# Order of the late items in the shared step schedule: the first query projection, the token sum and the spacing of the base taps

A Trainium2 kernel in raw Bass, reviewed for correctness before it was run.

## The reference

~~~python
import numpy as np
import jax
import jax.numpy as jnp
def _softmax(x, axis=-1):
    return jax.nn.softmax(x, axis=axis)
def _gelu(x):
    return jax.nn.gelu(x, approximate=True)
def _silu(x):
    return jax.nn.silu(x)
def _sigmoid(x):
    return jax.nn.sigmoid(x)
def _layernorm(x, axis=-1, eps=1e-05):
    m = jnp.mean(x, axis=axis, keepdims=True)
    v = jnp.var(x, axis=axis, keepdims=True)
    return (x - m) / jnp.sqrt(v + eps)
def _scatter_add(tgt, idx, src, axis=0):
    return tgt.at[idx].add(src)
def _segment_sum(src, seg, n):
    return jax.ops.segment_sum(src, seg, n)
kernel_name = 'mk_metaformer_d1_conv_nchw512_r2_c18b30'
def setup_inputs(seed: int=0):
    np.random.seed(seed)
    _w = jnp.asarray
    def _rec_inputs():
        import jax
        import jax.numpy as jnp
        _gk = jax.random.key(seed)
        x = -0.0003929 + 0.9999 * jax.random.normal(jax.random.fold_in(_gk, 1), (8, 256, 32, 32), jnp.float32)
        return x
    x = _rec_inputs()
    def _L0_conv_setup():
        import jax, jax.numpy as jnp
        import numpy as np
        DIM = 8
        EPS_ATT = 1e-15
        BN_EPS = 1e-05
        def conv2d(x, w, groups=1, padding=0):
            return jax.lax.conv_general_dilated(x, w, window_strides=(1, 1), padding=[(padding, padding), (padding, padding)], dimension_numbers=('NCHW', 'OIHW', 'NCHW'), feature_group_count=groups)
        key = jax.random.key(seed)
        ks = jax.random.split(key, 8)
        B, C, H, W = (8, 256, 32, 32)
        TD = 256
        s = lambda k, shape, fan: jax.random.normal(k, shape, jnp.float32) * (1.0 / np.sqrt(fan))
        return {'x': jax.random.normal(ks[0], (B, C, H, W), jnp.float32), 'qkv_w': s(ks[1], (3 * TD, C, 1, 1), C), 'agg_dw_w': s(ks[2], (3 * TD, 1, 5, 5), 25), 'agg_pw_w': s(ks[3], (3 * TD, 3 * TD // (3 * 32), 1, 1), 8), 'proj_w': s(ks[4], (C, 2 * TD, 1, 1), 2 * TD), 'bn_gamma': jnp.ones((C,), jnp.float32), 'bn_beta': jnp.zeros((C,), jnp.float32), 'bn_mean': jax.random.normal(ks[5], (C,), jnp.float32) * 0.1, 'bn_var': jax.random.uniform(ks[6], (C,), jnp.float32, 0.5, 1.5)}
    _L0_conv_all = _L0_conv_setup()
    _L0_conv_in = {k: v for k, v in _L0_conv_all.items() if k in ('qkv_w', 'agg_dw_w', 'agg_pw_w', 'proj_w', 'bn_gamma', 'bn_beta', 'bn_mean', 'bn_var')}
    del _L0_conv_all
    def _L0_ffn_setup():
        import jax, jax.numpy as jnp
        import numpy as np
        N_CONST = 6
        PARTITIONS_OF_6 = [(6,), (5, 1), (4, 2), (4, 1, 1), (3, 3), (3, 2, 1), (3, 1, 1, 1), (2, 2, 2), (2, 2, 1, 1), (2, 1, 1, 1, 1), (1, 1, 1, 1, 1, 1)]
        N_EXPERTS = 6
        TOP_K = 2
        def _partition_weights():
            w = np.zeros((len(PARTITIONS_OF_6), N_EXPERTS), dtype=np.float32)
            for i, partition in enumerate(PARTITIONS_OF_6):
                for j, part in enumerate(partition):
                    if j < N_EXPERTS:
                        w[i, j] = part / N_CONST
            return jnp.asarray(w)
        key = jax.random.key(seed)
        ks = jax.random.split(key, 6)
        B, S, D, F, E, P = (32, 1024, 256, 341, 6, 11)
        scale_in = 1.0 / np.sqrt(D)
        scale_hid = 1.0 / np.sqrt(F)
        return {'x': jax.random.normal(ks[0], (B, S, D), dtype=jnp.float32), 'router_w': jax.random.normal(ks[1], (P, D), dtype=jnp.float32) * scale_in, 'W1': jax.random.normal(ks[2], (E, D, F), dtype=jnp.float32) * scale_in, 'b1': jax.random.normal(ks[3], (E, F), dtype=jnp.float32) * 0.01, 'W2': jax.random.normal(ks[4], (E, F, D), dtype=jnp.float32) * scale_hid, 'b2': jax.random.normal(ks[5], (E, D), dtype=jnp.float32) * 0.01}
    _L0_ffn_all = _L0_ffn_setup()
    _L0_ffn_in = {k: v for k, v in _L0_ffn_all.items() if k in ('router_w', 'W1', 'b1', 'W2', 'b2')}
    del _L0_ffn_all
    return {'x': x, 'L0_conv_qkv_w': _L0_conv_in['qkv_w'], 'L0_conv_agg_dw_w': _L0_conv_in['agg_dw_w'], 'L0_conv_agg_pw_w': _L0_conv_in['agg_pw_w'], 'L0_conv_proj_w': _L0_conv_in['proj_w'], 'L0_conv_bn_gamma': _L0_conv_in['bn_gamma'], 'L0_conv_bn_beta': _L0_conv_in['bn_beta'], 'L0_conv_bn_mean': _L0_conv_in['bn_mean'], 'L0_conv_bn_var': _L0_conv_in['bn_var'], 'L0_ffn_router_w': _L0_ffn_in['router_w'], 'L0_ffn_W1': _L0_ffn_in['W1'], 'L0_ffn_b1': _L0_ffn_in['b1'], 'L0_ffn_W2': _L0_ffn_in['W2'], 'L0_ffn_b2': _L0_ffn_in['b2']}
def reference(x, L0_conv_qkv_w, L0_conv_agg_dw_w, L0_conv_agg_pw_w, L0_conv_proj_w, L0_conv_bn_gamma, L0_conv_bn_beta, L0_conv_bn_mean, L0_conv_bn_var, L0_ffn_router_w, L0_ffn_W1, L0_ffn_b1, L0_ffn_W2, L0_ffn_b2):
    import jax
    import jax.numpy as jnp
    def _L0_conv_ref(x, qkv_w, agg_dw_w, agg_pw_w, proj_w, bn_gamma, bn_beta, bn_mean, bn_var):
        import jax, jax.numpy as jnp
        import numpy as np
        DIM = 8
        EPS_ATT = 1e-15
        BN_EPS = 1e-05
        def conv2d(x, w, groups=1, padding=0):
            return jax.lax.conv_general_dilated(x, w, window_strides=(1, 1), padding=[(padding, padding), (padding, padding)], dimension_numbers=('NCHW', 'OIHW', 'NCHW'), feature_group_count=groups)
        B, _, H, W = x.shape
        qkv = conv2d(x, qkv_w)
        dw_groups = agg_dw_w.shape[0]
        pw_groups = qkv.shape[1] // agg_pw_w.shape[1]
        agg = conv2d(qkv, agg_dw_w, groups=dw_groups, padding=2)
        agg = conv2d(agg, agg_pw_w, groups=pw_groups)
        ms = jnp.concatenate([qkv, agg], axis=1)
        n_h = ms.shape[1] // (3 * DIM)
        t = ms.reshape(B, n_h, 3 * DIM, H * W).transpose(0, 1, 3, 2)
        q = jax.nn.relu(t[..., :DIM])
        k = jax.nn.relu(t[..., DIM:2 * DIM])
        v = t[..., 2 * DIM:]
        v = jnp.concatenate([v, jnp.ones(v.shape[:-1] + (1,), v.dtype)], axis=-1)
        kv = jnp.einsum('bhnd,bhne->bhde', k, v)
        out = jnp.einsum('bhnd,bhde->bhne', q, kv)
        out = out[..., :-1] / (out[..., -1:] + EPS_ATT)
        out = out.transpose(0, 1, 3, 2).reshape(B, n_h * DIM, H, W)
        out = conv2d(out, proj_w)
        inv = jax.lax.rsqrt(bn_var + BN_EPS) * bn_gamma
        out = out * inv[:, None, None] + (bn_beta - bn_mean * inv)[:, None, None]
        return out
    def _L0_ffn_ref(x, router_w, W1, b1, W2, b2):
        import jax, jax.numpy as jnp
        import numpy as np
        N_CONST = 6
        PARTITIONS_OF_6 = [(6,), (5, 1), (4, 2), (4, 1, 1), (3, 3), (3, 2, 1), (3, 1, 1, 1), (2, 2, 2), (2, 2, 1, 1), (2, 1, 1, 1, 1), (1, 1, 1, 1, 1, 1)]
        N_EXPERTS = 6
        TOP_K = 2
        def _partition_weights():
            w = np.zeros((len(PARTITIONS_OF_6), N_EXPERTS), dtype=np.float32)
            for i, partition in enumerate(PARTITIONS_OF_6):
                for j, part in enumerate(partition):
                    if j < N_EXPERTS:
                        w[i, j] = part / N_CONST
            return jnp.asarray(w)
        pw = _partition_weights()
        token_repr = x.mean(axis=1)
        logits = token_repr @ router_w.T
        probs = jax.nn.softmax(logits, axis=-1)
        topk_vals, topk_idx = jax.lax.top_k(probs, TOP_K)
        topk_vals = topk_vals / topk_vals.sum(axis=-1, keepdims=True)
        expert_weights = jnp.einsum('bk,bke->be', topk_vals, pw[topk_idx])
        expert_weights = jnp.where(expert_weights > 1e-06, expert_weights, 0.0)
        h = jax.nn.gelu(jnp.einsum('bsd,edf->ebsf', x, W1) + b1[:, None, None, :], approximate=False)
        out_e = jnp.einsum('ebsf,efd->ebsd', h, W2) + b2[:, None, None, :]
        return jnp.einsum('be,ebsd->bsd', expert_weights, out_e)
    def _gn(v, G=32, eps=1e-05):
        B_, C_, H_, W_ = v.shape
        g = v.reshape(B_, G, C_ // G, H_, W_)
        m = jnp.mean(g, axis=(2, 3, 4), keepdims=True)
        s = jnp.var(g, axis=(2, 3, 4), keepdims=True)
        return ((g - m) / jnp.sqrt(s + eps)).reshape(v.shape)
    def _ln_c(v, eps=1e-06):
        m = jnp.mean(v, axis=1, keepdims=True)
        s = jnp.var(v, axis=1, keepdims=True)
        return (v - m) / jnp.sqrt(s + eps)
    def _ln_t(v, eps=1e-05):
        m = jnp.mean(v, axis=-1, keepdims=True)
        s = jnp.var(v, axis=-1, keepdims=True)
        return (v - m) / jnp.sqrt(s + eps)
    def _to_tokens(v):
        B_, C_, H_, W_ = v.shape
        return v.reshape(B_, C_, H_ * W_).transpose(0, 2, 1)
    def _from_tokens(t, like):
        B_, C_, H_, W_ = like.shape
        return t.transpose(0, 2, 1).reshape(B_, C_, H_, W_)
    x = x + _L0_conv_ref(_ln_c(x), L0_conv_qkv_w, L0_conv_agg_dw_w, L0_conv_agg_pw_w, L0_conv_proj_w, L0_conv_bn_gamma, L0_conv_bn_beta, L0_conv_bn_mean, L0_conv_bn_var)
    t = _to_tokens(x)
    t = t + _L0_ffn_ref(_ln_t(t), L0_ffn_router_w, L0_ffn_W1, L0_ffn_b1, L0_ffn_W2, L0_ffn_b2)
    x = _from_tokens(t, x)
    return x
_drawn_inputs = setup_inputs
def setup_inputs(seed=0):
    import zlib
    import numpy as np
    out = dict(_drawn_inputs(seed))
    spreads = {'L0_conv_bn_gamma': (1.0, 0.6), 'L0_conv_bn_beta': (0.0, 0.1)}
    factors = {'L0_conv_bn_var': 17.264, 'L0_ffn_b1': 8.0, 'L0_ffn_b2': 8.0, 'L0_conv_agg_pw_w': 2.971}
    for name, (base, spread) in spreads.items():
        noise = np.random.default_rng([zlib.crc32(name.encode()), seed]).standard_normal(out[name].shape)
        drawn = base * np.exp(spread * noise) if base else spread * noise
        out[name] = jnp.asarray(drawn.astype(out[name].dtype))
    for name, factor in factors.items():
        out[name] = (out[name] * factor).astype(out[name].dtype)
    return out
~~~

## The kernel before

This version passed the check below.

Parts that the change does not touch are left out, as marked.

~~~python
import numpy as np
from contextlib import ExitStack
import concourse.bass as bass
from concourse import mybir
F32 = mybir.dt.float32
F16 = mybir.dt.float16
U32 = mybir.dt.uint32
ALU = mybir.AluOpType
ACT = mybir.ActivationFunctionType
AX_X = mybir.AxisListType.X
P = 128
B, C, HH, WW = 8, 256, 32, 32
T = HH * WW
CT = C // P
QKV = 3 * C
QT = QKV // P
DIM = 8
TAPS = 5
E, F = 6, 341
FT = (E * F + P - 1) // P
NP_ = 11
CH = 512
NCH = T // CH
TT = T // P
HG = P // DIM
RD = P + HG
WB = 2
GB = 4
LAG = 3
X_SCALE, W_SCALE, G_SCALE = 256.0, 64.0, 16.0
LN_C_EPS, LN_T_EPS, ATT_EPS, BN_EPS = 1e-6, 1e-5, 1e-15, 1e-5
CENTER = (TAPS // 2) * TAPS + TAPS // 2
LAST_TAP = CENTER + 1
BASE_TAPS = [CENTER + TAPS, CENTER - TAPS, CENTER - 1, CENTER + 2 * TAPS, CENTER - 2 * TAPS, CENTER - 2]
def base_taps(first, m):
    return (0 if m < 2 else len(BASE_TAPS)) if first else 3
def tap_order(first, pair):
    skip = BASE_TAPS[:base_taps(first, 2 * pair)] + [CENTER, LAST_TAP]
    return [CENTER] + [t for t in range(TAPS * TAPS) if t not in skip] + [LAST_TAP, None]
def tap_ops(first, pair):
    return sum(2 * len(tap_order(first, p)) for p in range(pair))
def schedule(a, d, c, f):
    o = []
    todo = list(range(NCH * FT)) if f else []
    def second(n):
        o.append(("second", n))
        if n % FT == FT - 1:
            o.append(("final", n // FT))
    def ffn(k):
        for _ in range(k):
            if todo:
                n = todo.pop(0)
                o.append(("ffn", n))
                if n > 0:
                    o.append(("gsplit", n - 1))
                if n >= LAG:
                    second(n - LAG)
    def with_base(items):
        for item in items:
            o.append(item)
            o.extend(waiting[:at_a_time])
            del waiting[:at_a_time]
    def qkv(m):
        with_base(("qkv", m, ch) for ch in range(NCH))
    def agg(*ms):
        o.extend(("agg", m, ch) for m in ms for ch in range(NCH))
    first = d and not c
    waiting = [("base", 1, m, i) for m in range(2, QT) for i in range(base_taps(first, m))] if d else []
    at_a_time = 6 if first else 1
    def spread_out(items, every):
        for n, item in enumerate(items):
            o.append(item)
            if n % every == every - 1:
                ffn(1)
    if d:
        qkv(4)
        qkv(5)
    ffn(1)
    if a:
        o.extend([("squares", 0), ("sums", 0)])
    if a and not d:
        o.append(("weights", 0))
    if c:
        agg(4, 5)
        at_a_time = 2
        with_base([("kv", 1, 0), ("kv", 1, 1)])
        at_a_time = 1
        o.append(("mask", 1))
    if a:
        o.append(("stats", 0, 0))
    ffn(1)
    if a:
        o.extend([("stats", 0, 1), ("rnorm", 0)])
    if c:
        spread_out([("att", 1, t) for t in range(TT)], 1)
        o.append(("scale", 1))
    ffn(1)
    if a:
        o.extend([("rbc", 0, ch) for ch in range(NCH)] + [("apply", 0)])
    if a and not d:
        o.append(("weights", 1))
    ffn(1)
    if c:
        o.extend(("back", 1, ch, g) for ch in range(NCH) for g in range(2))
    if a:
        o.extend([("high", 0), ("low", 0)])
    if c:
        with_base(("proj", ch, m) for ch in range(NCH) for m in range(CT))
    if d:
        o.append(("relu_q",))
        spread_out([("tok", t) for t in range(2)], 1)
    if c:
        o.extend([("squares", 1), ("sums", 1)])
    if d:
        spread_out([("tok", t) for t in range(2, TT)], 1)
        with_base([("kv", 0, 0), ("kv", 0, 1)])
        o.append(("mask", 0))
    if c:
        o.extend([("stats", 1, 0), ("rnorm", 1)])
    ffn(1)
    if d:
        spread_out([("att", 0, t) for t in range(TT)], 1)
        o.append(("scale", 0))
    if c:
        o.extend([("rbc", 1, ch) for ch in range(NCH)] + [("apply", 1)])
    ffn(2)
    if d:
        o.extend(("back", 0, ch, g) for ch in range(NCH) for g in range(2))
    if c:
        o.extend([("high", 1), ("low", 1)])
    ffn(1)
    if c:
        o.append(("usum",))
    if a:
        qkv(0)
        qkv(1)
    if c:
        o.append(("logits",))
    ffn(1)
    o.extend(waiting)
    if d:
        agg(0, 1)
    waiting = [("base", 0, m, i) for m in range(2) for i in range(base_taps(not d, m))] if a else []
    ffn(2)
    at_a_time = 2
    if a:
        qkv(2)
    if d:
        with_base(("agg", m, ch) for m in (2, 3) for ch in range(NCH))
    o.extend(waiting)
    if c and not a:
        o.append(("exp",))
    ffn(len(todo))
    if f:
        o.append(("gsplit", NCH * FT - 1))
        second(NCH * FT - LAG)
    for ch in range(NCH):
        if a:
            o.append(("qkv", 3, ch))
        if f:
            second(NCH * FT - LAG + 1 + ch)
    if c and a:
        o.append(("exp",))
    return o
BANKED = ("qkv", "agg", "kv", "stats", "rbc", "att", "back", "proj", "tok", "logits", "ffn")
def fills(order):
    return {it: n for n, it in enumerate([it for it in order if it[0] in BANKED])}
def past(s, k):
    return not isinstance(s, int) or s >= k
def build(nc, x, w_qkv, w_dw, w_pw, w_proj, bn, bn_rows, w_router, w1, b1, w2, b2, parts, out):
    with ExitStack() as ctx:
        def sb(name, shape, dt=F32):
            return ctx.enter_context(nc.sbuf_tensor(name, shape, dt))
        def sem(name):
            return ctx.enter_context(nc.semaphore(name))
        wqh, wql = (sb(n, [P, CT, QKV], F16) for n in ("wqh", "wql"))
        w1h, w1l = (sb(n, [P, CT, FT * P], F16) for n in ("w1h", "w1l"))
        w2h, w2l = (sb(n, [P, FT, C], F16) for n in ("w2h", "w2l"))
        wp = sb("wp", [P, 2 * CT, C])
        pw = sb("pw", [P, QT, P])
        dww = sb("dww", [P, QT, TAPS * TAPS])
        b1s = sb("b1s", [P, FT])
        b2s = sb("b2s", [P, CT, E])
        rws = sb("rws", [P, CT, NP_])
        pws = sb("pws", [P, FT + E, NP_])
        bnc = sb("bnc", [P, 4, CT])
        ident = sb("ident", [P, P])
        blk = sb("blk", [P, P])
        hm = sb("hm", [P, HG])
        mean_w = sb("mean_w", [P, P])
        spread = sb("spread", [P, P])
        iota11 = sb("iota11", [P, NP_])
        pbias = sb("pbias", [P, CT])
        xa = sb("xa", [P, CT, T])
        nrm = sb("nrm", [P, CT, T])
        xh, xl = (sb(n, [P, CT, T], F16) for n in ("xh", "xl"))
        yrs = [sb(f"yr{i}", [P, CT, T]) for i in range(2)]
        ths, tls = ([sb(f"{n}{i}", [P, CT, T], F16) for i in range(2)] for n in ("th", "tl"))
        rb = sb("rb", [P, T])
        qkvs = sb("qkvs", [P, QT, T])
        dwo = sb("dwo", [P, QT, T])
        qr = sb("qr", [P, 2, T])
        kt = sb("kt", [P, TT, 2, P])
        vt = sb("vt", [P, TT, 2, P + 2])
        ac = sb("ac", [P, 2, T])
        kvr = sb("kvr", [P, 2, P + 1])
        kvm = sb("kvm", [P, 2, RD])
        tapb = sb("tapb", [P, 2, T])
        den = sb("den", [P, TT, 2, HG])
        sum_b = sb("sum_b", [P, 2, CH])
        hb = sb("hb", [P, GB, CH])
        gh, gl = (sb(n, [P, GB, CH], F16) for n in ("gh", "gl"))
        st = [sb(f"st{i}", [P, 2, TT]) for i in range(2)]
        sv = [sb(f"sv{i}", [P, 4, TT]) for i in range(2)]
        mhalf = sb("mhalf", [P, TT])
        us = sb("us", [P, CT])
        lg = sb("lg", [P, 16])
        mx = sb("mx", [P, 8])
        ix = sb("ix", [P, 8], U32)
        rt = sb("rt", [P, 16])
        ex = sb("ex", [P, 16])
        wsel = sb("wsel", [P, 2, NP_])
        ewt = sb("ewt", [P, FT + E, NP_])
        ewr = sb("ewr", [P, FT + E])
        ews = [sb(f"ew{i}", [P, FT + E]) for i in range(2)]
        obt = sb("obt", [P, CT, E])
        ewg = [sb(f"ewg{i}", [P, FT + E]) for i in range(2)]
        obs = [sb(f"ob{i}", [P, CT]) for i in range(2)]
        w1r = dwo[:, 0:4, :].rearrange("p (k a) n -> p k (a n)", k=CT)
        wqr = dwo[:, 4:6, :].rearrange("p a n -> p (a n)")[:, 0:CT * QKV].rearrange("p (k n) -> p k n", k=CT)
        w2r = [yr[:].rearrange("p a (t n) -> p (a t) n", n=C) for yr in yrs]
        bnr = qr[:, :, 0:C]
        dacc = ctx.enter_context(nc.psum_tensor("dacc", [P, 2, T], F32))
        acc = ctx.enter_context(nc.psum_tensor("acc", [P, CT, CH], F32))
        wbk = [ctx.enter_context(nc.psum_tensor(f"wbk{i}", [P, CH], F32)) for i in range(WB)]
        wq_loaded = sem("wq_loaded")
        w1_loaded = sem("w1_loaded")
        bn_loaded = sem("bn_loaded")
        w_loaded = sem("w_loaded")
        x_loaded = sem("x_loaded")
        yr_loaded = sem("yr_loaded")
        w2_loaded = sem("w2_loaded")
        out_stored = sem("out_stored")
        mean_made = sem("mean_made")
        consts_made = sem("consts_made")
        setup_pool = sem("setup_pool")
        q_means = sem("q_means")
        w1_means = sem("w1_means")
        q_centred = sem("q_centred")
        w1_centred = sem("w1_centred")
        q_high = sem("q_high")
        w_high = sem("w_high")
        q_split = sem("q_split")
        weights_ready = sem("weights_ready")
        bn_root = sem("bn_root")
        setup_dve = sem("setup_dve")
        bank_filled = sem("bank_filled")
        bank_drained = sem("bank_drained")
        squared = [sem(f"squared{i}") for i in range(2)]
        summed = [sem(f"summed{i}") for i in range(2)]
        ln_chain = [sem(f"ln_chain{i}") for i in range(2)]
        diag_made = [sem(f"diag_made{i}") for i in range(2)]
        normed = [sem(f"normed{i}") for i in range(2)]
        high_made = [sem(f"high_made{i}") for i in range(2)]
        low_made = [sem(f"low_made{i}") for i in range(2)]
        taps = sem("taps")
        tap_scaled = sem("tap_scaled")
        tap_added = sem("tap_added")
        kvm_made = [sem(f"kvm_made{i}") for i in range(2)]
        rden_made = [sem(f"rden_made{i}") for i in range(2)]
        att_scaled = [sem(f"att_scaled{i}") for i in range(2)]
        q_relued = sem("q_relued")
        y_made = sem("y_made")
        u_made = sem("u_made")
        max_made = sem("max_made")
        exp_made = sem("exp_made")
        route = sem("route")
        g_high = sem("g_high")
        g_scaled = sem("g_scaled")
        g_low = sem("g_low")
        summed_up = sem("summed_up")
        acc_drained = sem("acc_drained")
        out_made = sem("out_made")
        ew_chain = sem("ew_chain")
        pool_gate = sem("pool_gate")
        dve_gate = sem("dve_gate")
        SEED = 4
        NB = CT * NCH
        ROUTE = 13
        block = ctx.enter_context(nc.Block())
        KINDS = [(1, 0, 0, 0), (1, 1, 0, 0), (1, 1, 1, 0), (1, 1, 1, 1), (0, 1, 1, 1), (0, 0, 1, 1), (0, 0, 0, 1)]
        FULL = KINDS[3]
        ORD = {k: schedule(*k) for k in KINDS}
        FIL = {k: fills(o) for k, o in ORD.items()}
        NF = {k: len(f) for k, f in FIL.items()}
        assert all(n % WB == 0 for n in NF.values()) and B % 2 == 0
        def tail(kind, s, it):
            before = FULL if kind == FULL and past(s, 4) else KINDS[KINDS.index(kind) - 1]
            return NF[before] - (FIL[before][it] + 1)
        def is_first(j):
            return isinstance(j, int) and j == 0
        def taps_done(j, pair):
            if is_first(j):
                return tap_ops(True, pair)
            return j * tap_ops(False, QT // 2) + (tap_ops(True, QT // 2) - tap_ops(False, QT // 2)
                                                  + tap_ops(False, pair))
        def base_done(j, m):
            def before(first, m):
                return sum(base_taps(first, i) for i in range(m))
            if is_first(j):
                return before(True, m)
            return j * before(False, QT) + (before(True, QT) - before(False, QT) + before(False, m))
        def drained_qkv(kind, s, base, d, m):
            if d == 1 and m < 4:
                return base - tail(kind, s, ("qkv", m, NCH - 1))
            return base + (FIL[kind]["qkv", m, NCH - 1] + 1)
        def clip(tap):
            dy, dx = tap // TAPS - TAPS // 2, tap % TAPS - TAPS // 2
            oy, iy, ny = max(0, -dy), max(0, dy), HH - abs(dy)
            ox, ix, nx = max(0, -dx), max(0, dx), WW - abs(dx)
            return (slice(oy, oy + ny), slice(ox, ox + nx)), (slice(iy, iy + ny), slice(ix, ix + nx))
        def run_steps(eng, step, peeled=4):
            base = 0
            for s in range(peeled):
                step(KINDS[min(s, 3)], s, s % 2, base)
                base += NF[KINDS[min(s, 3)]]
            pairs = (B - 4) // 2
            with eng.Fori(0, pairs) as it:
                step(FULL, it * 2 + peeled, peeled % 2, it * (2 * NF[FULL]) + base)
                step(FULL, it * 2 + (peeled + 1), 1 - peeled % 2, it * (2 * NF[FULL]) + (base + NF[FULL]))
            base += 2 * pairs * NF[FULL]
            for s in range(peeled + 2 * pairs, B + 3):
                kind = KINDS[max(3, 4 + s - B)]
                step(kind, s, s % 2, base)
                base += NF[kind]
        @block.sync
        def _(sp):
            sp.dma_start(wqr, w_qkv.rearrange("(k p) n -> p k n", p=P)).then_inc(wq_loaded, 16)
            sp.dma_start(xa[:], x[0].rearrange("(k p) n -> p k n", p=P)).then_inc(x_loaded, 16)
            sp.dma_start(w1r, w1.rearrange("(k p) n -> p k n", p=P)).then_inc(w1_loaded, 16)
            sp.dma_start(rws[:], w_router.rearrange("(k p) n -> p k n", p=P)).then_inc(w1_loaded, 16)
            sp.dma_start(bnc[:], bn).then_inc(bn_loaded, 16)
            for i in range(2):
                sp.dma_start(bnr[:, i, :], bn_rows[i:i + 1, :].to_broadcast([P, C])).then_inc(bn_loaded, 16)
            sp.dma_start(wp[:], w_proj.rearrange("(k p) n -> p k n", p=P)).then_inc(bn_loaded, 16)
# ... lines 346 to 376 left out
        def _(pe):
# ... lines 378 to 394 left out
            def step(kind, s, par, base):
# ... lines 396 to 400 left out
                for it in ORD[kind]:
# ... lines 402 to 410 left out
                    n += 1
                    if what == "qkv":
                        m, c = it[1:]
                        if m == 0 and c == 0:
# ... lines 415 to 431 left out
                    elif what == "tok":
                        t = it[1]
                        if t == 0:
                            pe.wait_ge(bank_drained, base + (FIL[kind]["qkv", 5, NCH - 1] + 1))
                        for i in range(4):
                            last = nc.tensor.transpose(b[:, i * P:(i + 1) * P], qkvs[:, 2 + i, t * P:(t + 1) * P],
# ... lines 438 to 517 left out
        def _(act):
            act.wait_ge(consts_made, 1)
            act.sem_inc(acc_drained, SEED)
            def step(kind, s, par, base):
# ... lines 522 to 527 left out
                for it in ORD[kind]:
# ... lines 529 to 561 left out
                    if what == "high":
                        L = it[1]
# ... lines 564 to 576 left out
                    if what == "squares":
                        L = it[1]
# ... lines 579 to 620 left out
                    n += 1
                    if what == "qkv":
                        m, c = it[1:]
                        if c == 0 and m % 2 == 0:
# ... lines 625 to 682 left out
        def _(pool):
# ... lines 684 to 756 left out
            def step(kind, s, par, base):
                j = s - 2
                jf = s - 3
                for it in ORD[kind]:
# ... lines 761 to 777 left out
                    elif what == "low":
                        L = it[1]
# ... lines 780 to 782 left out
                    elif what == "apply":
                        L = it[1]
# ... lines 785 to 813 left out
        def _(dve):
# ... lines 815 to 906 left out
            DIVIDE = {44: (2, 1, 0), 47: (2, 1, 1), 104: (1, 0, 0), 107: (1, 0, 1)}
            CARRIED = {8: "max", 16: "route"}
            OWN = {128: "max", 136: "route"}
# ... lines 910 to 978 left out
def kernel(x, L0_conv_qkv_w, L0_conv_agg_dw_w, L0_conv_agg_pw_w, L0_conv_proj_w, L0_conv_bn_gamma, L0_conv_bn_beta,
# ... lines 980 to 1010 left out
    args = [nc.dram_tensor(n, a.shape, F32, kind="ExternalInput").ap() for n, a in arrays.items()]
    out = nc.dram_tensor("out", (B, C, T), F32, kind="ExternalOutput").ap()
# ... lines 1013 to 1016 left out
~~~

## The change

The shared `schedule` fixes the order in which PE, ScalarE and GpSimd walk a pipelined step. The change puts the first query projection tile `qkv(0)` ahead of the token sum `usum`, so that its drained output reaches the depthwise taps of the next image sooner. It also drops the doubled rate at which the next image's base taps are slotted between the `agg` tiles, so that they spread more thinly over that stretch. Wait values still come from the generated order through `fills` and `tail`, and from the counts in `base_done`.

~~~diff
--- before.py
+++ after.py
@@ -128,12 +128,13 @@
         o.extend(("back", 0, ch, g) for ch in range(NCH) for g in range(2))
     if c:
         o.extend([("high", 1), ("low", 1)])
     ffn(1)
+    if a:
+        qkv(0)
     if c:
         o.append(("usum",))
     if a:
-        qkv(0)
         qkv(1)
     if c:
         o.append(("logits",))
     ffn(1)
@@ -141,9 +142,8 @@
     if d:
         agg(0, 1)
     waiting = [("base", 0, m, i) for m in range(2) for i in range(base_taps(not d, m))] if a else []
     ffn(2)
-    at_a_time = 2
     if a:
         qkv(2)
     if d:
         with_base(("agg", m, ch) for m in (2, 3) for ch in range(NCH))
~~~

## The check

The check is the build for the chip, then a run in the instruction-level simulator with its race detector on. The run must end, and the outputs must be finite and agree with the reference within bounds. The ways it can end:

A. it passes
B. a data race: two accesses to the same memory (SBUF, PSUM or DRAM) that nothing orders, a PSUM bank conflict among them
C. a semaphore race: a wait that different increments can meet, or an increment or clear that is not ordered with a wait and can change what the wait sees
D. deadlock or hang: instructions wait on each other for ever, whether the build finds the cycle, the simulator stops, or the run times out
E. NaN or inf turns up in an output or on the way
F. wrong values: finite, but they differ from the reference by more than the check allows
G. a read of memory that was never written or still holds another tile's data, or an access out of bounds
H. the build refuses the kernel: no space, an operand or instruction that the hardware rules do not allow, or a check of the builder such as low-precision accumulation
I. the chip stops the program with an error

## The review, before the run

Only `schedule` changes. The engine bodies are mostly left out, so the question is which engine's program moves and whether any wait value or implied order depended on the old place.

**Bank numbering.** `fills` numbers only kinds in `BANKED`. Neither `usum` nor `base` is in that tuple. The banked sequence in this area was `qkv 0`, `qkv 1`, `logits`, `agg 0`, `agg 1`, `qkv 2`, `agg 2`, `agg 3`, and it still is. Every `FIL`, `NF` and `tail` value is therefore unchanged. The assertion `n % WB == 0` holds as before, PE's sequence of bank fills is the same, and no bank changes owner.

**Hidden movement of base items.** `qkv(m)` runs through `with_base`, so moving `qkv(0)` could drag pending base items ahead of `usum`.
- In a step with `c` and `d`, the list holds 4 tiles × 3 = 12 items. `qkv(4)` and `qkv(5)` release 4, the two `kv` items release 4 at rate 2, and the four `proj` items release 4. The list is empty before `qkv(0)`.
- In kind `(1, 1, 0, 0)` there are 4 × 6 = 24 items, released 6 at a time by the four early `qkv` items. That kind has no `usum`.

Nothing is dragged along.

**Removed `at_a_time = 2`.** The second list has 2 × 3 = 6 items when `d` holds.
- In steady steps the rate is now 1. The four `agg` items release four, and `o.extend(waiting)` emits the last two.
- In kind `(1, 1, 0, 0)` the rate stays 6, so all six follow `("agg", 2, 0)`.
- In `(1, 0, 0, 0)` the list is empty because `base_taps(True, m)` is 0 for m < 2. Without `a` it is empty too.

No item is lost or repeated, and the (m, i) order is the same. `base_done` counts and slot alternation in the two halves of `tapb` therefore still agree. All six still follow `agg(0, 1)`, the last readers of `dwo` tiles 0 and 1, and they still follow `qkv(0)` and `qkv(1)`.

**Deadlock through the base taps.** The last two base items now come after `("agg", 3, 1)`. That tile needs pair 1 of the current image, not the base of the next image. A non-first image has 46 tap operations per pair. The divide for attention half 0 sits at 104 and 107, inside pair 2 (92 to 137). By its placement it should serve `att`/`scale`/`back` of half 0, which precede `qkv(0)`. Pairs 0 and 1 are then already finished when the reordered stretch starts. No cycle appears.

**Deadlock through `usum`.** If ScalarE runs `usum`, it now drains two `qkv 0` banks first. Those need PE's `qkv(0)`, which uses `xh` and `xl`, and the end of the old pair 0 taps. Neither needs `u_made`. `logits` still comes after `usum` and `qkv(1)`. The carried maximum at tap 8 and `exp` at the step's end remain after `logits`. If GpSimd runs `usum`, its own order hardly changes, since by the Trainium skill's PSUM page it cannot touch PSUM and so cannot drain `qkv`.

**Buffer lifetime.** The likely source of `usum` is `nrm` for layer 1. Its next writers are `squares` or `apply` of the following step, far beyond two drains. `us` is read by `logits`, which still follows.

**Tail kinds.** With `a` absent there is no `qkv(0)`, so `usum` stays where it was.

**Shapes and numerics.** No operand, dtype or scale changes. The base taps of each tile keep their order, so rounding is the same.

**Least trusted place.** The elementwise output of `usum`, if it has one, is not visible. SBUF is nearly full, so it probably goes to borrowed memory. If that were `qkvs[:, 0:2]`, dead only until `qkv(0)`, the move would overwrite fresh data. `rb`, `nrm` or `tapb` are the more natural places, and none of them changes state across `qkv(0)`. This is the one suspicion that no visible line closes.

Chances: A 0.90, B 0.03, C 0.01, D 0.03, E 0.005, F 0.02, G 0.003, H 0.001, I 0.001.

Forecast: A

## The result

The version passed the check.

## An earlier try

An earlier version of this change deadlocked:

~~~text
DeadlockException: Deadlock detected!
simulate(): machine quiescent with 61 timeline(s) still parked — deadlock:
  core 0 I-11177: parked on SemWait { wait: SyncWait { sync_type: semaphore, id: 139, ant_name: Some("tap_added"), wait_mode: sem_ge_imm, wait_value: Some(20), wait_reg: None }, receive_overhead_ns: 7 }
  core 0 I-11179: parked on DeviceAcquire { device: Engine { engine: DVE, component: WAIT_STAGE }, role: OTHER, parts: DeviceParts { mask: 65535, mode: 0 } }
  core 0 I-11181: parked on DeviceAcquire { device: Engine { engine: DVE, component: WAIT_STAGE }, role: OTHER, parts: DeviceParts { mask: 65535, mode: 0 } }
  core 0 I-11183: parked on DeviceAcquire { device: Engine { engine: DVE, component: WAIT_STAGE }, role: OTHER, parts: DeviceParts { mask: 65535, mode: 0 } }
  core 0 I-11185: parked on DeviceAcquire { device: Engine { engine: DVE, component: WAIT_STAGE }, role: OTHER, parts: DeviceParts { mask: 65535, mode: 0 } }
  core 0 I-11187: parked on DeviceAcquire { device: Engine { engine: DVE, component: WAIT_STAGE }, role: OTHER, parts: DeviceParts { mask: 65535, mode: 0 } }
[cut]
~~~

From that version to this one:

~~~diff
--- before.py
+++ after.py
@@ -25,19 +25,19 @@
 HG = P // DIM
 RD = P + HG
 WB = 2
 GB = 4
 LAG = 3
 X_SCALE, W_SCALE, G_SCALE = 256.0, 64.0, 16.0
 LN_C_EPS, LN_T_EPS, ATT_EPS, BN_EPS = 1e-6, 1e-5, 1e-15, 1e-5
 CENTER = (TAPS // 2) * TAPS + TAPS // 2
 LAST_TAP = CENTER + 1
-BASE_TAPS = [CENTER + TAPS, CENTER - TAPS, CENTER - 1, CENTER + 2 * TAPS, CENTER - 2 * TAPS]
+BASE_TAPS = [CENTER + TAPS, CENTER - TAPS, CENTER - 1, CENTER + 2 * TAPS, CENTER - 2 * TAPS, CENTER - 2]
 def base_taps(first, m):
     return (0 if m < 2 else len(BASE_TAPS)) if first else 3
 def tap_order(first, pair):
     skip = BASE_TAPS[:base_taps(first, 2 * pair)] + [CENTER, LAST_TAP]
     return [CENTER] + [t for t in range(TAPS * TAPS) if t not in skip] + [LAST_TAP, None]
 def tap_ops(first, pair):
     return sum(2 * len(tap_order(first, p)) for p in range(pair))
 def schedule(a, d, c, f):
     o = []
@@ -123,22 +123,23 @@
         o.append(("scale", 0))
     if c:
         o.extend([("rbc", 1, ch) for ch in range(NCH)] + [("apply", 1)])
     ffn(2)
     if d:
         o.extend(("back", 0, ch, g) for ch in range(NCH) for g in range(2))
     if c:
         o.extend([("high", 1), ("low", 1)])
     ffn(1)
+    if a:
+        qkv(0)
     if c:
         o.append(("usum",))
     if a:
-        qkv(0)
         qkv(1)
     if c:
         o.append(("logits",))
     ffn(1)
     o.extend(waiting)
     if d:
         agg(0, 1)
     waiting = [("base", 0, m, i) for m in range(2) for i in range(base_taps(not d, m))] if a else []
     ffn(2)
~~~

## Which parts matter

Each of these was run through the same check:

- the change without its part at lines 135 to 135 (from `qkv(0)`) of the kernel before: failed with a data race ("PsumBankConflict: PSUM bank conflict (core 0): Activation READ(wbk0) and the earlier PE WRITE(wbk0) both use PSUM bank 6, partitions 0-31, and nothing orders them: the earlier instruction is PE instruction #97 and engine Activation is only synchronized with PE instructions through #86. Two engines may not access one 2048-byte PSUM bank within the same 32-partition quadrant at the same time, reads included and whether or not their bytes overlap (here partitions 0-127 on PE and 0-127 on Activation): the bank is one single-ported RAM per partition and the h")
- the change without its part at lines 145 to 145 (from `at_a_time = 2`) of the kernel before: passed the check

## Why

**Bank numbering.** `fills` numbers only items whose kind is in `BANKED`. `usum` and `base` are not in that tuple. Around the move, the banked order stays `qkv 0`, `qkv 1`, `logits`, so `FIL`, `NF` and `tail` keep their values. A wait on `bank_filled` or `bank_drained` built from them keeps its number.

**What the move touches.** `usum` exists only when `c` holds, and `qkv(0)` only when `a` holds. With B = 8 the move changes the order only in steps 2 to 7. In steps 0 and 1 the list is the same on either side of the move. `usum` still precedes `logits`. The base list of the current image is empty by then: its 12 items leave as 4 at `qkv(4)` and `qkv(5)`, 4 at `("kv", 1, ...)` and 4 at `proj`. So `with_base` inside `qkv(0)` drags nothing along.

**The rate.** The second list has six items in every kind with `a` and `d`. `qkv(2)` also runs through `with_base` and reads the new list.
- Before, at rate 2, two items followed each of the two `qkv 2` items and two followed `("agg", 2, 0)`.
- Now, in steps 2 to 7, one item follows each `qkv 2` and each of the four `agg` items.
- In step 1 `at_a_time` is still 6, so all six follow `("qkv", 2, 0)`.

The count and the (m, i) order are unchanged, so `base_done` still fits. The run that kept `at_a_time = 2` passed too. This part is therefore not needed for correctness, at least together with the move.

**The slip that breaks it.** The failing run left out only the part at line 135, the removal of the old `qkv(0)`, while the new one stayed in. `qkv(0)` was then emitted twice. In step 0 the banked list has 14 entries, but the dict in `fills` has 12 keys:
- the second pair overwrites the first, so `qkv 0` maps to positions 6 and 7 where its first fills stand at 4 and 5;
- `NF` is 12 and even, so the assertion on `WB` does not object.

`run_steps` adds `NF` to `base`, so from step 1 on `base` is short of the real fills, by two in step 1, and waits counted from it can be met too early. That fits the reported "PSUM bank conflict" on `wbk0` between an Activation read and a PE write. This run shows what duplication does. It does not show that the new position is required.

**The earlier try.** It had five entries in `BASE_TAPS` and `qkv(0)` after `usum`. Its diff to this version shows no change at `at_a_time = 2`, so that line was already gone. It stopped with a wait for `tap_added` at 20. If `tap_added` counts one per base item, 20 is the whole base of the first image: 4 tiles × 5. Those items are all emitted in step 1, where the move changes nothing. On that reading the number of base taps is the likelier cause.

The lines that increment `tap_added` are left out, so the holder cannot be placed in code order and the cycle cannot be closed.

**Not settled.** Five taps with the move, and six taps with `qkv(0)` after `usum` and no `at_a_time = 2`, were not run. Which engine runs `usum`, and where any elementwise output goes, is not visible. The pass shows no more than that moving `qkv(0)` ahead of it raised no fault in this check.

## On a chip

Nothing shown was run on a chip. The Trainium skill's PSUM page says that hardware neither arbitrates nor stalls when two engines meet in one bank and quadrant, so the safety of `wbk0` and its partner rests on the semaphore counts checked here in simulation. Whether either reordering gains time is also open.

## The review in hindsight

The forecast was right. The deciding step was that neither `usum` nor `base` is in `BANKED`, together with the count showing the first base list empty before `qkv(0)`.

There is one real flaw. The review says "The four `agg` items release four, and `o.extend(waiting)` emits the last two", and that in kind `(1, 1, 0, 0)` "all six follow `("agg", 2, 0)`". It overlooked that `qkv(2)` comes after the list is rebuilt and also runs through `with_base`. In steady steps `qkv(2)` takes two items and the `agg` items take four, which leaves `o.extend(waiting)` empty. In step 1 all six follow `("qkv", 2, 0)`. The definition `with_base(("qkv", m, ch) for ch in range(NCH))` shows this.

So only one base item comes after `("agg", 3, 1)`, not two. In step 1 the change moves four of the six base items earlier, two from behind `("qkv", 2, 1)` and two from behind `("agg", 2, 0)`. The conclusions on count and order survive, but the deadlock argument was made for a slightly wrong order.

The doubt about a hidden output of `usum` was fairly marked as open, and the run raised no fault there.

## What to carry to other kernels

When items move in a generated order that also yields the wait values, check that the subsequence the numbering counts is unchanged and that each item appears exactly once. A dict keyed by item hides a duplicate, and here an evenness assertion did not catch it: the run with `qkv(0)` emitted twice ended in a PSUM bank conflict. When a helper drains a shared pending list, walk every caller of it after the list is rebuilt, not only the loop beside the edited line.
